# A change to a kernel

A Trainium2 kernel in raw Bass. Each change is traced through the code before it is run; then its result is given, and at the end why.

## The inputs

From the reference program:

~~~python
kernel_name = 'mk_prb_d1_jaxref_r8_0e0523'
~~~

The reference program's inputs, by name, type and shape:

~~~text
L0_attn_x: float32 [32, 256, 128]
L0_attn_Wq: float32 [128, 128]
L0_attn_bq: float32 [128]
L0_attn_Wk: float32 [128, 128]
L0_attn_bk: float32 [128]
L0_attn_Wv: float32 [128, 128]
L0_attn_bv: float32 [128]
L0_attn_Wl: float32 [128, 128]
L0_attn_bl: float32 [128]
L0_attn_Wo: float32 [128, 128]
L0_attn_bo: float32 [128]
L0_ffn_gate_w: float32 [128, 8]
L0_ffn_gate_b: float32 [8]
L0_ffn_w1: float32 [8, 128, 512]
L0_ffn_b1: float32 [8, 512]
L0_ffn_w2: float32 [8, 512, 128]
L0_ffn_b2: float32 [8, 128]
L0_ffn_ln_g: float32 [128]
L0_ffn_ln_b: float32 [128]
~~~

## The kernel

This version passes the check below. Parts that the changes do not touch are left out, as marked.

~~~python
from contextlib import ExitStack
import numpy as np
import concourse.bass as bass
from concourse import mybir
from concourse.alu_op_type import AluOpType as ALU
F32 = mybir.dt.float32
F32R = mybir.dt.float32r
I32 = mybir.dt.int32
ACT = mybir.ActivationFunctionType
AX = mybir.AxisListType
P = 128
D = 128
SEQ = 256
BLK = 512
T = BLK // P
H = 16
HD = D // H
PL = H // 4
E = 8
FF = 512
FC = FF // P
# ... lines 22 to 25 left out
NB = 16
NT = NB * T
TS = 2 * P
GROUPS = ((0, 16), (16, 32), (48, 16))
# ... lines 30 to 37 left out
SHARE = (0, 6, 6, 6, 5, 7, 7, 7, 7, 7, 7, 7, 7, 6, 0, 0)
FIRST = tuple(sum(SHARE[:b]) for b in range(NB + 1))
assert FIRST[NB] == NTILE and TILE0[1] in FIRST
W2, B1, B2, REC = 0, FF, FF + FC, FF + FC + D
WB, XB, YB = 4, 6, 4
PSLOTS = 4
UNITS = H
# ... lines 45 to 64 stand in the diff
    return range(FIRST[b], FIRST[b + 1])
def group_of(q):
    return sum(q >= t for t in TILE0) - 1
# ... lines 68 to 82 stand in the diff
    x_all = x.rearrange("(b s) (p u) d -> p (b s) (u d)", s=2, u=2)
    out_blk = out.rearrange("(b s) (p u) d -> b p s (u d)", s=2, u=2)
    with ExitStack() as ctx:
# ... lines 86 to 89 left out
        def sem(name):
            return ctx.enter_context(nc.semaphore(name))
# ... lines 92 to 95 left out
        m_dram = dram("m_dram", [2, H // 2, BLK])
        o_dram = dram("o_dram", [4, 32, PL, BLK])
        r_dram = dram("r_dram", [PL * 4, BLK])
        wrec = dram("wrec", [E, P, REC])
# ... lines 100 to 111 left out
        gb_bc = sb("gb_bc", [P, E])
# ... lines 113 to 115 left out
        ident = sb("ident", [P, P])
        tri, ones = sb("tri", [P, P]), sb("ones", [P, P])
        before = sb("before", [P, E, E])
# ... lines 119 to 126 left out
        xTf = sb("xTf", [P, 2, BLK])
# ... lines 128 to 131 left out
        mx = sb("mx", [P, T, H])
        mT = sb("mT", [H // 2, 2, BLK], F32R)
# ... lines 134 to 154 left out
        xg = sb("xg", [P, XB, 2, D])
        xgT = sb("xgT", [P, 2, TS])
# ... lines 157 to 162 left out
        s_ps = ps("s_ps", [P, 2, 2, BLK])
        c_ps = ps("c_ps", [P, 2, BLK])
        ab_ps = ps("ab_ps", [P, 2, BLK])
        a_ps, b_ps = ab_ps[:, 0, :], ab_ps[:, 1, :]
# ... lines 167 to 171 left out
        w_first, w_in, wrec_stored = sem("w_first"), sem("w_in"), sem("wrec_stored")
        small_ready, const_ready, pool_const, dve_const = sem("small_ready"), sem("const_ready"), sem("pool_const"), sem("dve_const")
# ... lines 174 to 176 left out
        ln1_step, rstd_ready, nmr_ready = sem("ln1_step"), sem("rstd_ready"), sem("nmr_ready")
        xn_ready, zeroed = sem("xn_ready"), [sem("zeroed0"), sem("zeroed1")]
        turned, xTf_ready, logits_ready = sem("turned"), sem("xTf_ready"), sem("logits_ready")
        z_ready, route_step, route_ps = sem("z_ready"), sem("route_step"), sem("route_ps")
        ranks_ready, counts_ready = sem("ranks_ready"), sem("counts_ready")
        te_ready, dest_ready = sem("te_ready"), sem("dest_ready")
        cleared = [sem(f"cleared{i}") for i in range(2)]
        sent = [sem(f"sent{g}") for g in range(NG)]
        gexp_ready, gates_step = sem("gexp_ready"), sem("gates_step")
        xT_ps_ready, xT_step = sem("xT_ps_ready"), sem("xT_step")
        q_ps_ready, k_ps_ready, v_ps_ready = sem("q_ps_ready"), sem("k_ps_ready"), sem("v_ps_ready")
        q_split, k_split, v_ready = sem("q_split"), sem("k_split"), sem("v_ready")
        strips_set, strips_stored = sem("strips_set"), sem("strips_stored")
        q_stored, k_stored, qk_loaded = sem("q_stored"), sem("k_stored"), sem("qk_loaded")
        max_scored, soft_scored, max_done = sem("max_scored"), sem("soft_scored"), sem("max_done")
        mT_ps_ready, mT_ready, m_stored = sem("mT_ps_ready"), sem("mT_ready"), sem("m_stored")
        m_loaded = [sem("m_loaded0"), sem("m_loaded1")]
        exp_done, av_done = sem("exp_done"), sem("av_done")
        o_out, o_stored = sem("o_out"), sem("o_stored")
        num_loaded, den_loaded = sem("num_loaded"), sem("den_loaded")
        recip_done, r_stored, r_loaded = sem("recip_done"), sem("r_stored"), sem("r_loaded")
        num_ready, wo_ps_ready = sem("num_ready"), sem("wo_ps_ready")
        x_in, xres_ready, base_ready = sem("x_in"), sem("xres_ready"), sem("base_ready")
        w_loaded = [sem(f"w_loaded{i}") for i in range(WB)]
        xg_loaded = [sem(f"xg_loaded{i}") for i in range(XB)]
        xg_ps_ready, xgT_ready = sem("xg_ps_ready"), sem("xgT_ready")
        up_done, gelu_done, down_done, y_done = sem("up_done"), sem("gelu_done"), sem("down_done"), sem("y_done")
        y_stored = [sem(f"y_stored{i}") for i in range(YB)]
        gathered = [sem("gathered0"), sem("gathered1")]
        mix_step, mixed, rstd2_ready = sem("mix_step"), sem("mixed"), sem("rstd2_ready")
# ... lines 207 to 213 left out
        def _(sp):
# ... lines 215 to 217 left out
            def load_x(k):
                sp.dma_start(xn[:, 16 * k:16 * k + 16, :].rearrange("p (s u) d -> p s (u d)", u=2),
                             x_all[:, 8 * k:8 * k + 8, :]).then_inc(x_all_in[k - 1], 16)
# ... lines 221 to 251 left out
            def store_q(b):
                sp.wait_ge(q_split, 2 * b + 2)
                if b > 0:
                    sp.wait_ge(qk_loaded, 32 * b)
                store_hl(q_dram, q_hl, (0, 0, 1), q_stored)
# ... lines 257 to 259 left out
            def load_qk(b):
                sp.wait_ge(q_stored, 48 * b + 48)
                sp.wait_ge(k_stored, 48 * b + 48)
                for strips, src in ((Qs, q_dram), (Ks, k_dram)):
                    sp.dma_start(strips[:, b % 2, :, :].bitcast(F32), src.rearrange("j r g n -> (j r) g n")).then_inc(qk_loaded, 16)
            def store_m(b, side):
                sp.wait_ge(mT_ready, 2 * b + side + 1)
                sp.dma_start(m_dram[side], mT[:, side, :].bitcast(F32)).then_inc(m_stored, 16)
            def load_m(b, side):
                sp.wait_ge(m_stored, 32 * b + 16 * side + 16)
                planes = slice(side * PL // 2, (side + 1) * PL // 2)
                sp.dma_start(Qs[24:P:32, b % 2, planes, :].bitcast(F32),
                             m_dram[side].rearrange("(g j) n -> j g n", j=4)).then_inc(m_loaded[side], 16)
            def store_o(b, side):
                sp.wait_ge(o_out, PL * b + 2 * side + 2)
                planes = slice(side * PL // 2, (side + 1) * PL // 2)
# ... lines 276 to 282 left out
            def store_r(b):
                sp.wait_ge(recip_done, b + 1)
                sp.dma_start(r_dram.rearrange("h (a c) -> (h a) c", a=8), den_c[:, :]).then_inc(r_stored, 16)
            def load_r(b):
                sp.wait_ge(r_stored, 16 * b + 16)
                sp.dma_start(rden[:, :], r_dram.unsqueeze(0).broadcast_to((HD, PL * 4, BLK))).then_inc(r_loaded, 16)
            def load_residual(b):
                if b > 0:
                    sp.wait_ge(base_ready, b)
                sp.dma_start(xres[:, :, :].rearrange("p (s u) d -> p s (u d)", s=2), x_blk[b]).then_inc(x_in, 16)
# ... lines 293 to 295 left out
            def max_half(b):
                qs = tiles_of(b)
# ... lines 298 to 305 stand in the diff
                        store_m(b, 1)
                    if i <= len(qs) - 1:
                        after_tile(qs[i - 1])
                    if i == mt0 + 1:
                        load_m(b, 0)
                    if i == RECIP_AT and b > 0:
# ... lines 312 to 334 stand in the diff
                sp.dma_start(dst, src).then_inc(w_first, 16)
            for dst, src in ((gw_sb[:, :], gate_w), (gb_bc[:, :], gate_b.partition_broadcast(P)),
                             (raw[:, 5, :], bl.partition_broadcast(P)), (b2_sb[:, :], b2t),
# ... lines 338 to 353 stand in the diff
            for q in range(WB):
                load_w(q)
            soft_half(0)
            for q in range(XB):
# ... lines 358 to 373 left out
        def _(pool):
# ... lines 375 to 392 left out
            def rstd_of(b):
                pool.wait_ge(ln1_step, b * LN1 + 3)
                if b >= 4:
                    pool.wait_ge(xn_ready, b - 3)
                nc.gpsimd.tensor_tensor(rstd[:, b % 4, :], vare[:, b % 4, :], half[:, 0:T], ALU.pow).then_inc(rstd_ready, 1)
# ... lines 398 to 430 left out
            def finish_block(c):
# ... lines 432 to 436 left out
                nc.gpsimd.tensor_tensor(fin[:, c % FINS, :, :], fin[:, c % FINS, :, :], xn[:, c * T:c * T + T, :],
                                        ALU.add).then_inc(fin_step, 1)
# ... lines 439 to 442 left out
            def send_some(n, batch):
                for i in range(n):
                    send(next(sends))
                    if batch is not None and i < 4:
                        rstd_of(4 * batch + i)
            def work(part, b):
# ... lines 449 to 455 stand in the diff
                    residual(b - 1)
# ... lines 457 to 463 stand in the diff
                    gather(FIRST_GATHER[part, b])
                    gather(FIRST_GATHER[part, b] + 1)
                for c in COMBINE.get((part, b), ()):
                    rstd2_of(c)
                    gather_next(c)
# ... lines 469 to 475 stand in the diff
            finish_block(NB - 2)
            residual(NB - 1)
            weigh_num(NB - 1)
            finish_block(NB - 1)
        @block.scalar
        def _(act):
# ... lines 482 to 489 left out
            act.dma_start(xs_dram[0].rearrange("(p n u) d -> p n (u d)", p=P, u=PIECE // D),
                          zero_src[0].unsqueeze(1).broadcast_to((P, pieces[0], PIECE))).then_inc(cleared[0], 16)
# ... lines 492 to 494 left out
                              zero_src[1]).then_inc(cleared[1], 16)
# ... lines 496 to 502 stand in the diff
                act.dma_start(wrec[e, :, W2:B1].rearrange("p (c d) -> p c d", c=FC),
                              w2[e].rearrange("(c p) d -> p c d", p=P)).then_inc(wrec_stored, 16)
            def ln1_apply(b):
                act.wait_ge(nmr_ready, b + 1)
                for i in range(T):
                    t = T * b + i
                    last = nc.scalar.activation(xn[:, t, :], xn[:, t, :], ACT.Identity, bias=nmr[:, b % 4, i:i + 1],
                                                scale=rstd[:, b % 4, i:i + 1])
                last.then_inc(xn_ready, 1)
            def take_xTf(b):
# ... lines 513 to 524 stand in the diff
                    act.wait_ge(down_done, q - 1)
                for c in range(FC):
                    if c % 2 == 0:
                        act.wait_ge(up_done, 2 * q + c // 2 + 1)
                    nc.scalar.activation(h[:, q % 2, c, :], c_ps[:, c // 2, c % 2 * TS:(c % 2 + 1) * TS], ACT.Gelu,
                                         bias=rec_buf[:, q % WB, B1 + c:B1 + c + 1]).then_inc(gelu_done, 1)
            def softmax_exp(b, n):
                act.wait_ge(soft_scored, b * UNITS + n + 1)
                if n % 2 == 0 and b * UNITS + n >= PSLOTS:
                    act.wait_ge(av_done, b * PAIRS + (n - PSLOTS) // 2 + 1)
# ... lines 535 to 567 stand in the diff
                    nc.scalar.activation(dm[:, t0:t0 + n], dm[:, t0:t0 + n], ACT.Exp, scale=1.0 / TEMP).then_inc(gexp_ready, 1)
            ln1_apply(0)
            ln1_apply(1)
            take_xTf(0)
            ln1_apply(2)
            take_xTf(1)
# ... lines 574 to 579 stand in the diff
        @block.vector
        def _(dve):
# ... lines 582 to 601 left out
            def setup_c():
                dve.wait_ge(setup_pe, 2)
                nc.vector.tensor_copy(wk_hi[:, :], c_ps[:, 1, 0:D])
                nc.vector.tensor_copy(wv_hi[:, :], c_ps[:, 1, D:2 * D]).then_inc(split_step, 1)
# ... lines 606 to 608 left out
                nc.vector.tensor_copy(v_bias[:, :], c_ps[:, 0, 0:D])
                nc.vector.tensor_tensor(cols[:, 3:4], c_ps[:, 0, D:D + 1], cols[:, 2:3], ALU.add).then_inc(small_ready, 1)
            def setup_d():
                dve.wait_ge(w_in, W_SMALL)
# ... lines 613 to 618 stand in the diff
                if b < 4:
                    dve.wait_ge(x_blk_in[b], 16)
                else:
                    dve.wait_ge(x_all_in[b // 4 - 1], 16)
                for t in range(T):
                    last = nc.vector.bn_stats(stats[:, t, :], xn[:, T * b + t, :])
                last.then_inc(ln1_step, 1)
                dve.wait_ge(ln1_step, b * LN1 + 1)
                nc.vector.memset(pause[:, :], 0.0)
                for t in range(T):
                    last = nc.vector.bn_aggr(mv[:, b % 4, t, :], stats[:, t, :])
                last.then_inc(ln1_step, 1)
                dve.wait_ge(ln1_step, b * LN1 + 2)
                if b >= 4:
                    dve.wait_ge(rstd_ready, b - 3)
                nc.vector.tensor_scalar(vare[:, b % 4, :], mv[:, b % 4, :, 1], EPS, None, ALU.add).then_inc(ln1_step, 1)
            def ln1_nmr(b):
                dve.wait_ge(rstd_ready, b + 1)
                if b >= 4:
                    dve.wait_ge(xn_ready, b - 3)
                nc.vector.scalar_tensor_tensor(nmr[:, b % 4, :], mv[:, b % 4, :, 0], -1.0, rstd[:, b % 4, :],
                                               ALU.mult, ALU.mult).then_inc(nmr_ready, 1)
# ... lines 641 to 646 stand in the diff
                nc.vector.tensor_tensor(z[:, T * b:T * b + T, :], a_ps[:, 0:T * E].rearrange("p (t e) -> p t e", e=E),
                                        gb_bc[:, :].unsqueeze(1).broadcast_to((P, T, E)), ALU.add).then_inc(z_ready, 1)
            def pick(g, vals, m, sel):
                t0, n = GROUPS[g]
# ... lines 651 to 748 left out
            def take_v(b):
                dve.wait_ge(v_ps_ready, b + 1)
                if b >= 2:
                    dve.wait_ge(av_done, PAIRS * (b - 1))
                nc.vector.tensor_tensor(V1[:, b % 2, :, :, 0:HD], b_ps.rearrange("p (t h d) -> p t h d", t=T, h=H),
                                        v_bias[:, :].rearrange("p (h d) -> p h d", h=H).unsqueeze(1).broadcast_to((P, T, H, HD)),
                                        ALU.add).then_inc(v_ready, 1)
            def take_max(b, n, banks):
                g, j, s = unit(n)
                dve.wait_ge(max_scored, b * UNITS + max_order(b).index(n) + 1)
# ... lines 759 to 769 stand in the diff
                    dve.wait_ge(y_stored[q % YB], 16 * (q // YB))
                nc.vector.tensor_tensor(ysb[:, q % YB, :, :], b_ps[:, 0:TS].rearrange("p (u d) -> p u d", u=2),
                                        rec_buf[:, q % WB, B2:REC].unsqueeze(1).broadcast_to((P, 2, D)),
                                        ALU.add).then_inc(y_done, 1)
            def take_o(b, g):
# ... lines 775 to 777 left out
                nc.vector.tensor_copy(o_sb[:, g, :], a_ps).then_inc(o_out, 1)
            def recip(b):
                dve.wait_ge(den_loaded, 16 * PL * (b + 1))
                nc.vector.reciprocal(den_c[:, :], den_c[:, :]).then_inc(recip_done, 1)
# ... lines 782 to 786 left out
            def mix(c, part):
# ... lines 788 to 801 left out
                if part == 2:
# ... lines 803 to 812 left out
                    nc.vector.tensor_scalar(vare2[:, c % 2, :], mv2[:, c % 2, :, 1], EPS, None, ALU.add).then_inc(mix_step, 1)
            def normalize(c):
                dve.wait_ge(rstd2_ready, c + 1)
                for t in range(T):
                    last = nc.vector.tensor_scalar(fin[:, c % FINS, t, :], fin[:, c % FINS, t, :], mv2[:, c % 2, t, 0:1],
                                                   rstd2[:, c % 2, t:t + 1], ALU.subtract, ALU.mult)
                last.then_inc(fin_norm, 1)
            def max_half(b):
                qs = tiles_of(b)
                cs = COMBINE.get(("M", b), ())
                units = own_units(b)
# ... lines 824 to 829 stand in the diff
                            ln1_nmr(4 * batch + i - 1)
                        if 4 <= i < 7:
                            take_z(4 * batch + i - 4)
                    if b == 0:
# ... lines 834 to 836 left out
                            split_q(1)
# ... lines 838 to 852 stand in the diff
                        take_y(qs[i - 1])
                    if batch is not None:
                        for j in ((0, 1), (2, 3))[i] if i < 2 else ():
                            ln1_stats(4 * batch + j)
# ... lines 857 to 871 left out
                if batch is not None:
# ... lines 873 to 889 stand in the diff
                        if n == Q_AT:
                            split_q(b + 2)
                        if n == K_AT:
                            split_k(b + 2)
                    if n == WO_AT and b > 0:
                        attn_add(b - 1)
# ... lines 896 to 903 stand in the diff
            ln1_stats(0)
            ln1_stats(1)
            ln1_nmr(0)
# ... lines 907 to 911 left out
            ln1_nmr(3)
            take_xT(0)
            setup_c()
# ... lines 915 to 927 stand in the diff
                soft_half(b)
            for c in COMBINE[("S", NB - 1)]:
                normalize(c)
# ... lines 931 to 933 left out
        def _(pe):
# ... lines 935 to 938 left out
            def setup_b():
# ... lines 940 to 943 left out
                nc.tensor.transpose(a_ps[:, D:2 * D], raw[:, 2, :], ident[:, :]).then_inc(setup_pe, 1)
                pe.wait_ge(dve_const, 4)
# ... lines 946 to 948 left out
                nc.tensor.matmul(c_ps[:, 0, D:D + 1], raw[:, 4, :], cols[:, 1:2], start=True, stop=True).then_inc(setup_pe, 1)
            def turn_b2():
                pe.wait_ge(w_in, W_SMALL)
                pe.wait_ge(small_ready, 1)
                nc.tensor.transpose(c_ps[0:E, 1, 0:D], b2_sb[:, :], ident[:, :]).then_inc(setup_pe, 1)
# ... lines 954 to 970 stand in the diff
                pe.wait_ge(xTf_ready, b + 1)
                pe.wait_ge(*a_free)
                for t in range(T):
                    last = nc.tensor.matmul(a_ps[:, t * E:(t + 1) * E], xTf[:, b % 2, t * P:(t + 1) * P], gw_sb[:, :], start=True, stop=True)
                last.then_inc(logits_ready, 1)
                return z_ready, b + 1
            def count_slots(g, bank, free):
                pe.wait_ge(ranks_ready, g + 1)
                pe.wait_ge(*free)
# ... lines 980 to 998 left out
            def make_k(b, b_free):
                pe.wait_ge(xT_step, 2 * b + 2)
                pe.wait_ge(*b_free)
                split_product(b_ps, wk_hi[:, :], wk_lo[:, :], xT[:, 0, :], xT[:, 1, :]).then_inc(k_ps_ready, 1)
                return k_split, 2 * b + 2
            def make_v(b, b_free):
                pe.wait_ge(*b_free)
                for t in range(T):
                    tok = slice(t * P, (t + 1) * P)
                    last = split_product(b_ps[:, tok], xT[:, 0, tok], xT[:, 1, tok], wv_hi[:, :], wv_lo[:, :])
                last.then_inc(v_ps_ready, 1)
                return v_ready, b + 1
            def attn_out(b, b_free):
                pe.wait_ge(num_ready, b + 1)
                pe.wait_ge(*b_free)
                for t in range(T):
                    last = nc.tensor.matmul(b_ps[:, t * D:(t + 1) * D], num[:, t * P:(t + 1) * P], wo_sb[:, :],
# ... lines 1016 to 1026 stand in the diff
                g, j, s = unit(n)
                if n == 0:
                    pe.wait_ge(qk_loaded, 32 * b + 32)
                for u in range(2):
                    for d in range(2):
                        rows = slice(32 * (j + d), 32 * (j + d) + 24)
                        last = nc.tensor.matmul(banks[:, d, u * SEQ:(u + 1) * SEQ],
                                                Qs[rows, b % 2, g, s * SEQ + u * P:s * SEQ + (u + 1) * P],
                                                Ks[rows, b % 2, g, s * SEQ:(s + 1) * SEQ], start=True, stop=True)
                last.then_inc(max_scored, 1)
            def soft_scores(b, n):
# ... lines 1038 to 1040 left out
                if n == UNITS // 2:
# ... lines 1042 to 1049 stand in the diff
                        last = nc.tensor.matmul(s_ps[:, n % 2, d, u * SEQ:(u + 1) * SEQ],
                                                Ks[rows, b % 2, g, s * SEQ + u * P:s * SEQ + (u + 1) * P],
                                                Qs[rows, b % 2, g, s * SEQ:(s + 1) * SEQ], start=True, stop=True)
                last.then_inc(soft_scored, 1)
            def weigh(b, m, a_free):
                g, s = m // 2, m % 2
                if s == 0:
                    pe.wait_ge(*a_free)
                pe.wait_ge(exp_done, b * UNITS + 2 * m + 2)
                for u in range(2):
                    for j in range(4):
                        rows = slice(32 * j, 32 * j + 2 * HD)
                        last = nc.tensor.matmul(a_ps[rows, s * SEQ:(s + 1) * SEQ], V1[:, b % 2, 2 * s + u, 4 * j + g, :],
                                                prob[:, (2 * m + j // 2) % PSLOTS, j % 2, u * SEQ:(u + 1) * SEQ],
# ... lines 1064 to 1076 stand in the diff
                for c in range(FC):
                    if c_free is not None:
                        if c == 0:
                            pe.wait_ge(*c_free)
                    elif c % 2 == 0:
                        pe.wait_ge(gelu_done, FC * (q - 1) + c + 2)
                    last = nc.tensor.matmul(c_ps[:, c // 2, c % 2 * TS:(c % 2 + 1) * TS], w1_buf[:, q % WB, c * P:(c + 1) * P],
                                            xgT[:, q % 2, :], start=True, stop=True)
                    if c % 2 == 1:
                        last.then_inc(up_done, 1)
# ... lines 1087 to 1096 left out
            def max_half(b, a_free, b_free):
                qs = tiles_of(b)
                k = len(qs)
                units = own_units(b)
# ... lines 1101 to 1106 stand in the diff
                    if b == 0:
# ... lines 1108 to 1110 left out
                            b_free = make_q(1, b_free)
# ... lines 1112 to 1131 stand in the diff
                        if 3 <= i < 7:
                            a_free = logits(4 * batch + i - 3, a_free)
                        if 2 <= i < 6:
                            b_free = turn_x(4 * batch + i - 2, b_free)
                    if i == 4 and g is not None:
# ... lines 1137 to 1166 stand in the diff
                        if n == Q_AT:
                            b_free = make_q(b + 2, b_free)
                        if n == K_AT:
# ... lines 1170 to 1175 stand in the diff
            turn_x(0, s_free)
# ... lines 1177 to 1192 stand in the diff
            attn_out(NB - 1, b_free)
# ... lines 1194 to 1222 left out
~~~

## The check

Each version is built for the chip and then run in the instruction-level simulator with its race detector on. The run must end, and the outputs must be finite and agree with the reference within bounds. A version can fail by a data race, a semaphore race, a deadlock, NaN or inf, wrong values, a read of memory that it has not written, or a refusal by the build. The simulator fills memory that was never written with NaN and refuses most reads of bytes that still belong to an earlier tile.

## Change 1, to the kernel above

~~~diff
--- before.py
+++ after.py
@@ -45,20 +45,20 @@
 PAIRS = UNITS // 2
 FINS = 4
 STEPS = 7
-PAIR_AT, FIRST_PAIR_AT = (0, 2, 3, 4, 5), (0, 0, 1, 1, 2, 2, 3, 3)
+PAIR_AT, FIRST_PAIR_AT = (0, 2, 3, 4, 5), (0, 1, 2, 2, 3, 3, 4, 4)
 RECIP_AT = 3
-EARLY = (0, 1, 2, 3, 4, 5)
-EARLY_AT = (1, 4, 7, 8, 11, 12)
-V_AT, TURN_AT, Q_AT, K_AT, WO_AT = 1, 3, 6, 9, 12
+LAST = NB - 2
+EARLY, EARLY_AT = (0, 2, 4, 1, 3, 5), (1, 3, 5, 8, 10, 12)
+V_AT, TURN_AT, Q_AT, K_AT, WO_AT = 0, 2, 6, 9, 12
 XG_AT, UP_AT = 14, 15
-LN_IN = {0: 1, 1: 2, 3: 3}
+LN_IN = {1: 2, 3: 3}
 ROUTE_IN = {2: 1, 4: 2}
 GATES_IN = {0: 0, 2: 1, 4: 2}
 SLOTS = (0, 1, 0)
 COMBINE = {("M", 6): (0,), ("M", 7): (1,), ("M", 8): (2,), ("M", 9): (3,),
-           ("M", 11): (4, 5), ("M", 12): (6, 7), ("M", 13): (8, 9),
-           ("M", 14): (10, 11), ("S", 14): (12,), ("M", 15): (13,), ("S", 15): (14, 15)}
-MIX_AT = (((2, 6, 9),), ((0, 1, 2), (6, 8, 10)))
+           ("M", 11): (4, 5), ("S", 11): (6,), ("M", 12): (7, 8), ("S", 12): (9,), ("M", 13): (10, 11),
+           ("S", 14): (12, 13), ("S", 15): (14, 15)}
+MIX_AT = {("S", 11): ((4, 7, 11),), ("S", 12): ((4, 7, 11),), ("S", 14): ((3, 5, 7), (9, 11, 13)), ("S", 15): ((0, 1, 2), (6, 8, 10))}
 SEND = {("S", 2): 8, ("M", 3): 8, ("S", 3): 8, ("M", 4): 8, ("S", 5): 6, ("S", 6): 5, ("S", 7): 5}
 FIRST_GATHER = {("M", 5): 0, ("S", 10): 4}
 def tiles_of(b):
@@ -68,15 +68,20 @@
 def group_of_block(b):
     return sum(b * T >= t for t, _ in GROUPS) - 1
 def mt_at(b):
-    return (3, 5) if b == 0 else (2, 6)
+    return (4, 5) if b == 0 else (2, 6)
 def unit(n):
     return n // 4, n % 2 * 2, n // 2 % 2
 def own_units(b):
     first, steps = (0, FIRST_PAIR_AT) if b == 0 else (len(EARLY), PAIR_AT)
     assert first + 2 * len(steps) == UNITS
-    return {at: [first + 2 * i for i in range(len(steps)) if steps[i] == at] for at in steps}
+    return {at: [first + 2 * i for i in range(len(steps)) if steps[i] == at] for at in steps} if b < LAST else {}
+def early_units(b):
+    if b >= NB:
+        return {}
+    return dict(zip(EARLY_AT, EARLY)) if b < LAST else {n: n ^ 1 for n in range(UNITS)}
 def max_order(b):
-    return list(range(UNITS)) if b == 0 else [*EARLY, *range(len(EARLY), UNITS)]
+    early = [] if b == 0 else list(early_units(b).values())
+    return early + [n for n in range(UNITS) if n not in early]
 def build(nc, x, wq, bq, wk, bk, wv, bv, wl, wlp, bl, blp, wo, bo, gate_w, gate_b, w1, b1t, w2, b2t,
           ln_g, ln_b, out):
     x_blk = x.rearrange("(b s) (p u) d -> b p s (u d)", s=2, u=2)
@@ -298,8 +303,12 @@
                 mt0, mt1 = mt_at(b)
                 if b > 0:
                     store_o(b - 1, 1)
+                if b >= LAST:
+                    store_m(b, 1)
+                    load_m(b, 1)
+                if b > 0:
                     load_num(b - 1)
-                for i in range(1, STEPS):
+                for i in range(1, STEPS if b < LAST else 0):
                     if i == mt0:
                         store_m(b, 0)
                     if i == mt1:
@@ -312,23 +321,31 @@
                         store_r(b - 1)
                     if i == RECIP_AT + 1 and b > 0:
                         load_r(b - 1)
-                load_m(b, 1)
+                if b < LAST:
+                    load_m(b, 1)
             def soft_half(b):
                 qs = tiles_of(b)
                 if len(qs):
                     after_tile(qs[-1])
+                if b >= LAST:
+                    store_r(b - 1)
+                    load_r(b - 1)
                 for c in COMBINE.get(("S", b - 1), ()):
                     store_out(c)
-                load_residual(b)
+                if b + 2 < NB:
+                    store_q(b + 2)
                 store_o(b, 0)
                 if b + 2 < NB:
-                    store_q(b + 2)
                     store_k(b + 2)
+                load_residual(b)
                 if FIRST[b + 1] == TILE0[1]:
                     for q in range(TILE0[1], TILE0[1] + XB):
                         load_xg(q)
                 for c in COMBINE.get(("M", b), ()):
                     store_out(c)
+                if LAST <= b + 1 < NB:
+                    store_m(b + 1, 0)
+                    load_m(b + 1, 0)
             for b in range(4):
                 load_first_x(b)
             for dst, src in ((raw[:, 0, :], wq), (raw[:, 1, :], wk), (raw[:, 4, :], wlp), (cols[:, 0:1], bq)):
@@ -338,16 +355,15 @@
                              (res_bias[:, :], bo.partition_broadcast(P)), (raw[:, 6, :], ln_b.partition_broadcast(P)),
                              (wo_sb[:, :], wo), (lng_bc[:, :], ln_g.partition_broadcast(P))):
                 sp.dma_start(dst, src).then_inc(w_in, 16)
+            load_x(1)
             store_q(0)
             store_k(0)
             sp.wait_ge(strips_stored, 32)
             load_qk(0)
-            load_x(1)
             sp.wait_ge(dve_const, 5)
             sp.dma_start(wrec[:, :, B2:REC], b2_rows[:, :].unsqueeze(1).broadcast_to((E, P, D))).then_inc(wrec_stored, 16)
             store_q(1)
             store_k(1)
-            load_qk(1)
             max_half(0)
             load_x(2)
             sp.wait_ge(wrec_stored, WREC_DMAS)
@@ -449,7 +465,7 @@
                 earlier = ("S", b - 1) if part == "M" else ("M", b)
                 batch = LN_IN.get(b) if part == "M" else None
                 n = SEND.get((part, b), 0)
-                if batch is not None and not n and b > 0:
+                if batch is not None and not n:
                     for i in range(4):
                         rstd_of(4 * batch + i)
                 if part == "M" and b > 0:
@@ -457,7 +473,7 @@
                 for c in COMBINE.get(earlier, ()):
                     finish_block(c)
                 send_some((n + 1) // 2, batch)
-                if part == "M" and b > 0:
+                if part == ("M" if b < LAST else "S") and b > 0:
                     weigh_num(b - 1)
                 send_some(n // 2, None)
                 if (part, b) in FIRST_GATHER:
@@ -469,7 +485,9 @@
             for b in range(4):
                 rstd_of(b)
             nc.gpsimd.memset(zero_src[1], 0.0).then_inc(zeroed[1], 1)
-            send_some(GROUPS[0][1], LN_IN[0])
+            for b in range(4, 8):
+                rstd_of(b)
+            send_some(GROUPS[0][1], None)
             for b in range(NB):
                 work("M", b)
                 work("S", b)
@@ -496,7 +514,8 @@
             def load_qk(b):
                 act.wait_ge(q_stored, 48 * b + 48)
                 act.wait_ge(k_stored, 48 * b + 48)
-                act.wait_ge(soft_scored, UNITS * (b - 1))
+                if b >= 2:
+                    act.wait_ge(soft_scored, UNITS * (b - 1))
                 for strips, src in ((Qs, q_dram), (Ks, k_dram)):
                     act.dma_start(strips[:, b % 2, :, :].bitcast(F32), src.rearrange("j r g n -> (j r) g n")).then_inc(qk_loaded, 16)
             def store_record(e):
@@ -513,12 +532,17 @@
                 act.wait_ge(turned, b + 1)
                 if b >= 2:
                     act.wait_ge(logits_ready, b - 1)
-                nc.scalar.copy(xTf[:, b % 2, :], s_ps[:, b // 2, b % 2, :] if b < 4 else b_ps).then_inc(xTf_ready, 1)
-            def take_xg(q, bank):
+                nc.scalar.copy(xTf[:, b % 2, :], s_ps[:, b // 2 % 2, b % 2, :] if b < 8 else b_ps).then_inc(xTf_ready, 1)
+            def take_xg(q):
                 act.wait_ge(xg_ps_ready, q + 1)
                 if q >= 2:
                     act.wait_ge(up_done, 2 * (q - 1))
-                nc.scalar.copy(xgT[:, q % 2, :], bank[:, 0:TS]).then_inc(xgT_ready, 1)
+                nc.scalar.copy(xgT[:, q % 2, :], a_ps[:, 0:TS]).then_inc(xgT_ready, 1)
+            def take_first_xg(q):
+                act.wait_ge(xg_ps_ready, q + 2)
+                if q >= 2:
+                    act.wait_ge(up_done, 2 * q)
+                nc.scalar.copy(xgT[:, :, :], b_ps.rearrange("p (a n) -> p a n", a=2)).then_inc(xgT_ready, 2)
             def gelu(q):
                 act.wait_ge(w_loaded[q % WB], 32 * (q // WB + 1))
                 if q >= 2:
@@ -535,33 +559,33 @@
                 nc.scalar.activation(prob[:, n % PSLOTS], s_ps[:, n % 2], ACT.Exp, scale=SCALE).then_inc(exp_done, 1)
             def max_half(b):
                 qs = tiles_of(b)
-                if b > 0 and b + 1 < NB:
-                    load_qk(b + 1)
+                batch = LN_IN.get(b)
+                if b == 0:
+                    for e in range(E):
+                        store_record(e)
+                    act.dma_start(wrec[:, :, B1:B2].rearrange("e p c -> p e c"),
+                                  b1t.rearrange("p (e c) -> p e c", e=E)).then_inc(wrec_stored, 16)
+                    load_qk(1)
                 for i in range(STEPS):
-                    if b == 0 and 0 < i < 5:
-                        store_record(2 * i - 2)
-                        store_record(2 * i - 1)
                     if b in (1, 2) and 0 < i < 6:
                         clear_piece(5 * b + i - 6)
-                    if b in LN_IN and 3 <= i < 7:
-                        take_xTf(4 * LN_IN[b] + i - 3)
-                    if b in LN_IN and 1 <= i < 5:
-                        ln1_apply(4 * LN_IN[b] + i - 1)
+                    if batch is not None and 3 <= i < 7:
+                        take_xTf(4 * batch + i - 3)
+                    if batch is not None and 2 <= i < 6:
+                        ln1_apply(4 * batch + i - 2)
                     if i < len(qs):
                         gelu(qs[i])
                         if 0 < i < len(qs) - 1:
-                            take_xg(qs[i + 1], a_ps)
-                if b == 0:
-                    act.dma_start(wrec[:, :, B1:B2].rearrange("e p c -> p e c"),
-                                  b1t.rearrange("p (e c) -> p e c", e=E)).then_inc(wrec_stored, 16)
+                            take_xg(qs[i + 1])
+                    if i == 2 and b > 0 and b + 1 < NB:
+                        load_qk(b + 1)
             def soft_half(b):
-                ahead_of = tiles_of(b + 1) if b + 1 < NB else ()
                 if b == 0:
                     act.wait_ge(cleared[0], 16)
                 for n in range(UNITS):
                     softmax_exp(b, n)
-                    if n in (XG_AT, UP_AT) and len(ahead_of):
-                        take_xg(ahead_of[n - XG_AT], b_ps)
+                    if n == XG_AT and b + 1 < NB and SHARE[b + 1]:
+                        take_first_xg(FIRST[b + 1])
                 if b in GATES_IN:
                     act.wait_ge(gates_step, 4 * GATES_IN[b] + 1)
                     t0, n = GROUPS[GATES_IN[b]]
@@ -574,6 +598,14 @@
             ln1_apply(3)
             take_xTf(2)
             take_xTf(3)
+            ln1_apply(4)
+            ln1_apply(5)
+            take_xTf(4)
+            ln1_apply(6)
+            take_xTf(5)
+            ln1_apply(7)
+            take_xTf(6)
+            take_xTf(7)
             for b in range(NB):
                 max_half(b)
                 soft_half(b)
@@ -613,6 +645,7 @@
                 dve.wait_ge(small_ready, 1)
                 nc.vector.tensor_tensor(v_bias[:, :], v_bias[:, :], raw[:, 5, :], ALU.add)
                 nc.vector.tensor_tensor(res_bias[:, :], res_bias[:, :], raw[:, 6, :], ALU.add)
+            def take_b2():
                 dve.wait_ge(setup_pe, 3)
                 nc.vector.tensor_copy(b2_rows[:, :], c_ps[0:E, 1, 0:D]).then_inc(dve_const, 1)
             def ln1_stats(b):
@@ -641,6 +674,10 @@
             def take_first_z():
                 dve.wait_ge(logits_ready, 4)
                 nc.vector.tensor_tensor(z[:, 0:16, :], c_ps[:, 0, 0:16 * E].rearrange("p (t e) -> p t e", e=E),
+                                        gb_bc[:, :].unsqueeze(1).broadcast_to((P, 16, E)), ALU.add).then_inc(z_ready, 4)
+            def take_second_z():
+                dve.wait_ge(logits_ready, 8)
+                nc.vector.tensor_tensor(z[:, 16:32, :], c_ps[:, 1, 0:16 * E].rearrange("p (t e) -> p t e", e=E),
                                         gb_bc[:, :].unsqueeze(1).broadcast_to((P, 16, E)), ALU.add).then_inc(z_ready, 4)
             def take_z(b):
                 dve.wait_ge(logits_ready, b + 1)
@@ -759,11 +796,11 @@
                 nc.vector.tensor_reduce(mx[:, 2 * s:2 * s + 2, 4 * g + j:4 * g + j + 2].rearrange("p u j -> p j u"),
                                         banks.rearrange("p j (u k) -> p j u k", u=2),
                                         axis=AX.X, op=ALU.max).then_inc(max_done, 1)
-            def take_mT(b, side):
+            def take_mT(b, side, bank):
                 dve.wait_ge(mT_ps_ready, 2 * b + side + 1)
                 if b > 0:
                     dve.wait_ge(m_stored, 32 * b)
-                nc.vector.tensor_copy(mT[:, side, :], b_ps[0:H // 2, :]).then_inc(mT_ready, 1)
+                nc.vector.tensor_copy(mT[:, side, :], bank[0:H // 2, :]).then_inc(mT_ready, 1)
             def take_y(q):
                 dve.wait_ge(down_done, q + 1)
                 if q >= YB:
@@ -824,6 +861,11 @@
                 g = ROUTE_IN.get(b)
                 batch = LN_IN.get(b)
                 mt0, mt1 = mt_at(b)
+                if b >= LAST:
+                    take_mT(b, 1, a_ps)
+                    for c in COMBINE.get(("S", b - 1), ()):
+                        normalize(c)
+                    return
                 for i in range(STEPS):
                     if batch is not None:
                         if 1 <= i < 5:
@@ -838,15 +880,17 @@
                         if i == 2:
                             split_k(1)
                     if i == mt0:
-                        take_mT(b, 0)
+                        take_mT(b, 0, b_ps)
                     if i == mt1:
-                        take_mT(b, 1)
+                        take_mT(b, 1, a_ps)
                     for n in units.get(i, ()):
                         take_max(b, n, s_ps[:, 0])
                         take_max(b, n + 1, s_ps[:, 1])
                     if i == 0:
                         for c in COMBINE.get(("S", b - 1), ()):
                             normalize(c)
+                        if b == 0:
+                            take_second_z()
                     if i == RECIP_AT and b > 0:
                         recip(b - 1)
                     if 0 < i < len(qs):
@@ -873,17 +917,20 @@
                     take_z(4 * batch + 3)
             def soft_half(b):
                 cs = COMBINE.get(("S", b), ())
+                early = early_units(b + 1)
                 if SHARE[b]:
                     take_y(FIRST[b + 1] - 1)
                 if b - 1 in GATES_IN:
                     gate_values(GATES_IN[b - 1])
                 for n in range(UNITS):
-                    if n in EARLY_AT and b + 1 < NB:
-                        take_max(b + 1, EARLY[EARLY_AT.index(n)], c_ps)
+                    if n == V_AT and b + 1 < NB:
+                        take_v(b + 1)
+                    if n in early:
+                        take_max(b + 1, early[n], c_ps)
                     if n % 4 == 3:
                         take_o(b, n // 4)
-                    if n == V_AT and b + 1 < NB:
-                        take_v(b + 1)
+                    if n == RECIP_AT and b >= LAST:
+                        recip(b - 1)
                     if b + 2 < NB:
                         if n == TURN_AT:
                             take_xT(b + 2)
@@ -896,8 +943,10 @@
                     if n == 5:
                         for c in COMBINE.get(("M", b), ()):
                             normalize(c)
+                    if n == XG_AT and LAST <= b + 1 < NB:
+                        take_mT(b + 1, 0, b_ps)
                     for k, c in enumerate(cs):
-                        at = MIX_AT[len(cs) - 1][k]
+                        at = MIX_AT["S", b][k]
                         if n in at:
                             mix(c, at.index(n))
             setup_a()
@@ -915,13 +964,20 @@
             split_q(0)
             split_k(0)
             setup_d()
+            for b in range(4, 8):
+                ln1_stats(b)
+            ln1_nmr(4)
+            ln1_nmr(5)
             take_first_z()
             route_first(0)
+            ln1_nmr(6)
+            ln1_nmr(7)
             route_second(0)
             route_ranks(0)
             take_counts(0)
             route_places(0)
             gate_gap(0)
+            take_b2()
             take_v(0)
             for b in range(NB):
                 max_half(b)
@@ -954,17 +1010,21 @@
             def turn_x(b, b_free):
                 pe.wait_ge(xn_ready, b + 1)
                 pe.wait_ge(*b_free)
-                bank = s_ps[:, b // 2, b % 2, :] if b < 4 else b_ps
+                bank = s_ps[:, b // 2 % 2, b % 2, :] if b < 8 else b_ps
                 for t in range(T):
                     last = nc.tensor.transpose(bank[:, t * P:(t + 1) * P], xn[:, b * T + t, :], ident[:, :])
                 last.then_inc(turned, 1)
                 return xTf_ready, b + 1
             def first_logits(b):
-                pe.wait_ge(small_ready, 1)
+                if b < 4:
+                    pe.wait_ge(small_ready, 1)
+                else:
+                    pe.wait_ge(dve_const, 5)
                 pe.wait_ge(w_in, W_SMALL)
                 pe.wait_ge(xTf_ready, b + 1)
                 for t in range(T):
-                    last = nc.tensor.matmul(c_ps[:, 0, (b * T + t) * E:(b * T + t + 1) * E], xTf[:, b % 2, t * P:(t + 1) * P],
+                    at = (b % 4 * T + t) * E
+                    last = nc.tensor.matmul(c_ps[:, b // 4, at:at + E], xTf[:, b % 2, t * P:(t + 1) * P],
                                             gw_sb[:, :], start=True, stop=True)
                 last.then_inc(logits_ready, 1)
             def logits(b, a_free):
@@ -1016,11 +1076,11 @@
                                             start=True, stop=True)
                 last.then_inc(wo_ps_ready, 1)
                 return base_ready, b + 1
-            def make_mT(b, side, b_free):
+            def make_mT(b, side, bank, free):
                 pe.wait_ge(max_done, b * UNITS + (side + 1) * UNITS // 2)
-                pe.wait_ge(*b_free)
+                pe.wait_ge(*free)
                 for t in range(T):
-                    last = nc.tensor.transpose(b_ps[0:H // 2, t * P:(t + 1) * P], mx[:, t, side * H // 2:(side + 1) * H // 2], ident[:, :])
+                    last = nc.tensor.transpose(bank[0:H // 2, t * P:(t + 1) * P], mx[:, t, side * H // 2:(side + 1) * H // 2], ident[:, :])
                 last.then_inc(mT_ps_ready, 1)
                 return mT_ready, 2 * b + side + 1
             def max_scores(b, n, banks):
@@ -1042,8 +1102,10 @@
                     pe.wait_ge(m_loaded[1], b * 16 + 16)
                 if n >= 2:
                     pe.wait_ge(exp_done, b * UNITS + n - 1)
+                elif b < LAST:
+                    pe.wait_ge(max_done, b * UNITS + UNITS - 1 + n)
                 else:
-                    pe.wait_ge(max_done, b * UNITS + UNITS - 1 + n)
+                    pe.wait_ge(exp_done, (b - 1) * UNITS + UNITS - 1 + n)
                 for u in range(2):
                     for d in range(2):
                         rows = slice(32 * (j + d), 32 * (j + d) + 25)
@@ -1064,13 +1126,22 @@
                                                 start=u == 0, stop=u == 1)
                 last.then_inc(av_done, 1)
                 return o_out, b * PL + g + 1
-            def turn_xg(q, bank, free):
+            def turn_xg(q, a_free):
                 pe.wait_ge(xg_loaded[q % XB], 16 * (q // XB + 1))
-                pe.wait_ge(*free)
+                pe.wait_ge(*a_free)
                 for u in range(2):
-                    last = nc.tensor.transpose(bank[:, u * P:(u + 1) * P], xg[:, q % XB, u, :], ident[:, :])
+                    last = nc.tensor.transpose(a_ps[:, u * P:(u + 1) * P], xg[:, q % XB, u, :], ident[:, :])
                 last.then_inc(xg_ps_ready, 1)
                 return xgT_ready, q + 1
+            def turn_first_xg(q, b_free):
+                pe.wait_ge(*b_free)
+                for i in (q, q + 1):
+                    pe.wait_ge(xg_loaded[i % XB], 16 * (i // XB + 1))
+                    for u in range(2):
+                        at = (i % 2 * 2 + u) * P
+                        last = nc.tensor.transpose(b_ps[:, at:at + P], xg[:, i % XB, u, :], ident[:, :])
+                    last.then_inc(xg_ps_ready, 1)
+                return xgT_ready, q + 2
             def up(q, c_free):
                 pe.wait_ge(xgT_ready, q + 1)
                 pe.wait_ge(w_loaded[q % WB], 32 * (q // WB + 1))
@@ -1101,6 +1172,8 @@
                 g = ROUTE_IN.get(b)
                 batch = LN_IN.get(b)
                 mt0, mt1 = mt_at(b)
+                if b >= LAST:
+                    return make_mT(b, 1, a_ps, a_free), b_free
                 for i in range(STEPS):
                     if 0 < i < k:
                         up(qs[i], None)
@@ -1112,20 +1185,20 @@
                         if i == 2:
                             b_free = make_k(1, b_free)
                     if i == mt0:
-                        b_free = make_mT(b, 0, b_free)
+                        b_free = make_mT(b, 0, b_ps, b_free)
                     if i == mt1:
-                        b_free = make_mT(b, 1, b_free)
+                        a_free = make_mT(b, 1, a_ps, a_free)
                     for n in units.get(i, ()):
                         for m in (n, n + 1):
                             if b > 0 and m < len(EARLY) + 2:
                                 pe.wait_ge(exp_done, (b - 1) * UNITS + UNITS - 1 + m % 2)
                             elif b == 0 and m < 2:
-                                pe.wait_ge(xTf_ready, 4)
+                                pe.wait_ge(xTf_ready, 8)
                             else:
                                 pe.wait_ge(max_done, b * UNITS + m - 1)
                             max_scores(b, m, s_ps[:, m % 2])
                     if 0 < i < k - 1:
-                        a_free = turn_xg(qs[i + 1], a_ps, a_free)
+                        a_free = turn_xg(qs[i + 1], a_free)
                     if 0 < i < k:
                         b_free = down(qs[i - 1], b_free)
                     if batch is not None:
@@ -1137,30 +1210,32 @@
                         a_free = count_slots(g, a_ps, a_free)
                 return a_free, b_free
             def soft_half(b, a_free, b_free):
+                early = early_units(b + 1)
                 soft_scores(b, 0)
                 soft_scores(b, 1)
-                ahead_of = tiles_of(b + 1) if b + 1 < NB else ()
+                first_tile = FIRST[b + 1] if b + 1 < NB and SHARE[b + 1] else None
                 if SHARE[b]:
                     b_free = down(FIRST[b + 1] - 1, b_free)
                 for n in range(UNITS):
                     if n + 2 < UNITS:
                         soft_scores(b, n + 2)
-                    if n in EARLY_AT and b + 1 < NB:
-                        at = EARLY_AT.index(n)
+                    if n in early:
+                        at = max_order(b + 1).index(early[n])
                         if at:
                             pe.wait_ge(max_done, (b + 1) * UNITS + at)
-                        elif FIRST[b + 1]:
+                        elif b == 0:
+                            pe.wait_ge(z_ready, 8)
+                        else:
                             pe.wait_ge(gelu_done, FC * FIRST[b + 1])
-                        max_scores(b + 1, EARLY[at], c_ps)
-                    if n == XG_AT and len(ahead_of):
-                        b_free = turn_xg(ahead_of[0], b_ps, b_free)
-                    if n == UP_AT and len(ahead_of):
-                        b_free = turn_xg(ahead_of[1], b_ps, b_free)
-                        up(ahead_of[0], (max_done, (b + 1) * UNITS + len(EARLY)))
+                        max_scores(b + 1, early[n], c_ps)
+                    if n == XG_AT and first_tile is not None:
+                        b_free = turn_first_xg(first_tile, b_free)
+                    if n == UP_AT and first_tile is not None:
+                        up(first_tile, (max_done, (b + 1) * UNITS + len(EARLY)))
+                    if n == V_AT and b + 1 < NB:
+                        b_free = make_v(b + 1, b_free)
                     if n % 2 == 1:
                         a_free = weigh(b, n // 2, a_free)
-                    if n == V_AT and b + 1 < NB:
-                        b_free = make_v(b + 1, b_free)
                     if b + 2 < NB:
                         if n == TURN_AT:
                             b_free = make_xT(b + 2, b_free)
@@ -1170,6 +1245,8 @@
                             b_free = make_k(b + 2, b_free)
                     if n == WO_AT and b > 0:
                         b_free = attn_out(b - 1, b_free)
+                    if n == XG_AT and LAST <= b + 1 < NB:
+                        b_free = make_mT(b + 1, 0, b_ps, b_free)
                 return a_free, b_free
             b_free = make_xT(0, (dve_const, 1))
             s_free = (dve_const, 1)
@@ -1177,16 +1254,24 @@
             turn_x(1, s_free)
             setup_b()
             b_free = make_q(0, b_free)
-            b_free = make_k(0, b_free)
             turn_x(2, s_free)
             first_logits(0)
+            b_free = make_k(0, b_free)
             turn_x(3, s_free)
             first_logits(1)
             first_logits(2)
             first_logits(3)
             turn_b2()
+            turn_x(4, (xTf_ready, 1))
+            turn_x(5, (xTf_ready, 2))
             a_free = count_slots(0, a_ps, (dve_const, 4))
             b_free = make_v(0, b_free)
+            first_logits(4)
+            turn_x(6, (xTf_ready, 3))
+            first_logits(5)
+            turn_x(7, (xTf_ready, 4))
+            first_logits(6)
+            first_logits(7)
             for b in range(NB):
                 a_free, b_free = max_half(b, a_free, b_free)
                 a_free, b_free = soft_half(b, a_free, b_free)
~~~

### Trace

1. Hunks in order.
- Constants: `FIRST_PAIR_AT`, `LAST = NB - 2` = 14, `EARLY`, `EARLY_AT`, `V_AT`, `TURN_AT`, `LN_IN`, `COMBINE`, and `MIX_AT` now keyed by (part, block).
- Helpers: `mt_at`, `own_units`, `early_units`, `max_order`. From block 14 on, all 16 units are scored early, as `n ^ 1`.
- SP `max_half`/`soft_half`: `store_m`, `load_m`, `store_r`, `load_r` move for b >= 14; `store_q` goes before `store_o`.
- SP start: `load_x(1)` earlier, `load_qk(1)` removed.
- Pool: `rstd_of(4..7)` earlier; `weigh_num` moves for late blocks.
- ACT: `load_qk` guard; `take_xTf` banks for 8 blocks; `take_first_xg` copies two tiles; `store_record` calls and `load_qk(1)` at the start of block 0; other `load_qk` at `i == 2`; `ln1_apply(4..7)`.
- DVE: `take_b2` split out, `take_second_z`, `take_mT` bank argument, early `take_max` by dict, startup LN for blocks 4..7.
- PE: `turn_x` banks, `first_logits(4..7)` into c_ps bank 1, `make_mT` bank, `soft_scores` wait, `turn_first_xg`, early `max_scores` by dict.

2. Startup, s_ps. `turn_x(4)` writes `s_ps[0,0]`, last used by block 0, and waits `(xTf_ready, 1)`. `turn_x(5)`, `(6)`, `(7)` wait 2, 3, 4 for banks [0,1], [1,0], [1,1]. Each wait covers the previous copy out of that bank. `take_xTf(4)` overwrites `xTf[:,0]` after `logits_ready >= 3`, which is `first_logits(2)`. The first max scores wait `(xTf_ready, 8)`. Closed.

3. Startup, c_ps bank 1. `turn_b2` writes it after `small_ready`; `take_b2` reads it and brings dve_const to 5; `first_logits(4)` waits `(dve_const, 5)`. Can this lock? `take_b2` follows `take_counts(0)`, and PE issues `count_slots(0)` before `first_logits(4)`. `count_slots` needs ranks_ready, from DVE after `ln1_nmr(7)`, which needs rstd_ready 8 from Pool and xn_ready 4 from ACT's `ln1_apply(3)`. None of those needs `first_logits(4)`. On PE, `turn_x(5)` needs xn_ready 6, hence `ln1_nmr(5)`, which DVE issues before `take_first_z`. No cycle. `take_second_z` waits logits_ready 8, and the first early score of block 1 waits `(z_ready, 8)` = 4 + 4. Closed.

4. LN inputs for blocks 4..7. `ln1_stats(4)` waits `x_all_in[0]`, which `load_x(1)` now increments before SP's `store_q(0)`. rstd slot 0 is rewritten by `rstd_of(4)` after xn_ready 1, and nmr slot 0 by `ln1_nmr(4)` after xn_ready 1. Closed.

5. ACT `load_qk(1)` in block 0. It waits `q_stored` 96 and `k_stored` 96. SP's `store_q(1)` waits q_split 4 and qk_loaded 32, so block 0's increments of qk_loaded are complete before block 1's begin. `store_record` is a DMA with no wait. With `LN_IN.get(0)` None and `SHARE[0]` = 0, block 0's max part needs nothing further from ACT. Closed, for both deadlock and a mixed semaphore.

6. General early scoring, blocks 1..13. `early_units` gives {1:0, 3:2, 5:4, 8:1, 10:3, 12:5}. `max_order` is [0,2,4,1,3,5,6,...], so the waits on `max_done` at positions 1..5 and `take_max`'s `max_order(b).index(n) + 1` agree. The first unit issued is 0, so `if n == 0: pe.wait_ge(qk_loaded, 32 * b + 32)` comes before any read of the new strips. Closed for these blocks.

7. Early scoring for block 14, in `soft_half(13)`. `early_units(14)` is `{n: n ^ 1 ...}` = {0:1, 1:0, 2:3, ...}, and `max_order(14)` = [1,0,3,2,...]. At n = 0, PE has `early[0]` = 1 and `at` = 0. It runs `pe.wait_ge(gelu_done, FC * FIRST[14])`, then `max_scores(14, 1, c_ps)`. Inside, unit(1) gives g = 0, j = 2 × (1 % 2) = 2, s = 0. The `n == 0` test is false, so no wait on qk_loaded is made. The matmuls read `Qs[64:88, 0, 0, ...]` and `Ks[64:88, 0, 0, ...]`, and rows 96:120 for d = 1. Unit 0, with the wait for 480, comes only at n = 1.

8. Does another path order those reads after the DMA? The writer is ACT's `load_qk(14)`, issued in `max_half(13)` at `i == 2`, writing `strips[:, 0, :, :]` with all rows and planes and adding 32 to qk_loaded. Its completion shows only as qk_loaded 480.
- `gelu_done` and `exp_done` from ACT come after the DMA was issued, not after it landed. The Trainium skill's DMA page says only the full semaphore increment shows that data has landed; an engine's later instructions do not.
- `soft_scores(13, 0)` and its successors depend on block 13's max and m data. SP's printed `store_m`/`load_m` wait mT_ready and m_stored, neither fed by `load_qk(14)`.
- SP's `store_q(15)` does wait `qk_loaded, 32 * 15` = 480, but only after q_split 32. That split needs PE's `make_q(15)` at `Q_AT` = 6, later than n = 0.
- `store_q(14)` waited only 448.
Lines 1038 to 1040 of `soft_scores` are left out; that function serves block 13, whose own operands need at most 448. `max_scores` itself is printed whole.

9. So the read at n = 0 of `soft_half(13)` and the DMA write to the same SBUF bytes have nothing between them. A DMA that usually lands first does not order them. `soft_half(14)` repeats this for block 15 with `Qs[:, 1]`: unit 1 first, and the wait for 512 only on unit 0.

10. Remaining late-block moves. `make_mT(14, 0)` at n = 14 waits max_done 14·16 + 8, covering units 0..7 in the order 1,0,3,2,...,7,6. `make_mT(14, 1, a_ps)` waits for all 16. `soft_scores(14, 0)` and `(14, 1)` wait exp_done 13·16 + 15 and + 16, the last users of s_ps slots 0 and 1, since maxima now go through c_ps. Closed.

11. `recip(13)` moves to n = 3 of `soft_half(14)`. SP's `store_r(13)` and `load_r(13)` open its `soft_half(14)`, Pool's `weigh_num(13)` runs in `work("S", 14)`, and PE's `attn_out(13)` is at n = 12. The order is consistent, with no cycle in the printed lines.

12. `turn_first_xg(q)` transposes two tiles into b_ps at (i % 2) × 256. The FIRST values at the blocks using it are 0, 6, 12, 18, 23, 30, ...; 23 is odd, so tile 23 would land in the upper half and 24 in the lower. `take_first_xg` copies half a to `xgT[:, a]`, and `xgT[:, q % 2]` is what `up` reads, so parity matches. Its waits, xg_ps_ready q + 2 and up_done 2q, cover all earlier tiles. Closed.

13. Ranking. The missing `qk_loaded` wait ahead of unit 1 for block 14 holds on every schedule, because no chain of semaphores connects the two accesses. Nothing printed fails earlier. The forecast is a data race between ACT's strip load and PE's first early score of block 14.

Verdict before the run: it fails with a data race (chance of passing: 5 in 100).

### Result

The version failed with a semaphore race.

~~~text
SemaphoreRace: SP (I-98) waits for semaphore $157 m_stored >= 16, which can be met by SP (I-94) (incremented it to 16) and also by SP (I-96) (incremented it to 32): on hardware the wait may pass after either.
~~~

## Trying a fix

The message names `load_m(0, 0)`, whose wait for `m_stored` is 16. SP I-94 is then likely `store_m(0, 0)`, raising it to 16, and I-96 `store_m(0, 1)`, raising it to 32. Change 1 turned `mt_at(0)` from (3, 5) into (4, 5). At i = 5 SP now reaches `i == mt1` first and issues the second store, and only then `i == mt0 + 1` with the wait. Both stores are in flight, so a count of 16 may mix their increments. SP must issue that wait before the second store; swapping the branches supplies this and keeps the new schedule. Blocks 1 to 13 use (2, 6), and later blocks already wait first. Separately, steps 7 to 9 found unit 1 of blocks 14 and 15 scored before the `qk_loaded` wait; tying the wait to the first unit of `max_order(b)` supplies it.

~~~diff
--- before.py
+++ after.py
@@ -312,10 +312,10 @@
                     if i == mt0:
                         store_m(b, 0)
+                    if i == mt0 + 1:
+                        load_m(b, 0)
                     if i == mt1:
                         store_m(b, 1)
                     if i <= len(qs) - 1:
                         after_tile(qs[i - 1])
-                    if i == mt0 + 1:
-                        load_m(b, 0)
                     if i == RECIP_AT and b > 0:
                         store_r(b - 1)
@@ -1086,5 +1086,5 @@
             def max_scores(b, n, banks):
                 g, j, s = unit(n)
-                if n == 0:
+                if n == max_order(b)[0]:
                     pe.wait_ge(qk_loaded, 32 * b + 32)
                 for u in range(2):
~~~

The second store's increments now come after the wait for 16 in SP's order. The `qk_loaded` wait precedes unit 1 for blocks 14 and 15 and stays on unit 0 elsewhere. It cannot close a cycle: `load_qk(14)` needs stores from `soft_half(12)` and scores of block 12. Moving `load_m` ahead of `after_tile` adds no dependence on another engine. The larger risk is another fault hidden in the late-block moves or left-out lines. Chance of passing: 72 in 100.

The patched version passed the check.

The run confirms that issuing the wait for 16 ahead of block 0's second store cures the reported race; the patched version was not run on a chip. It gives up the overlap of block 0's two stores. "SP must issue that wait before the second store" is too strong: a semaphore per side in `store_m`, `load_m` and `take_mT` would also separate the counts. No run tested the `qk_loaded` hunk alone.

## Why change 1 failed

The rule that decides the case comes from the message, and the Trainium skill's DMA page agrees: with two DMAs in flight on one semaphore, a wait can pass before the earlier one has fully landed. Before the change `(3, 5)` protected these lines, with the first store at 3, the load at 4 and the second store at 5. A chip could load stale `m_dram[0]` bytes; not run.

The trace in hindsight. Step 1 listed `mt_at`, but no later step ran block 0 with `return (4, 5) if b == 0 else (2, 6)`. Step 10 treated only the late blocks' maxima moves, and step 13 then claimed "Nothing printed fails earlier", which was false. It was assumed that moving mt0 by one step left SP's order alone. The order of the unchanged branches in SP's loop had to be read with adjacent values. The collision falls in block 0, long before block 13.

The missing `qk_loaded` wait of steps 7 to 9 is a real gap in the printed `max_scores`. The patched version replaces the guard `if n == 0` with `if n == max_order(b)[0]`, so it no longer has the gap. That race would come later and was not reported; that it alone would have failed is not run.

To carry over. When a change moves the step at which a DMA is issued, list per block the order of stores and waits on each shared semaphore, and check that every increment which an intermediate count leaves out is ordered after the wait for that count, or after the increments that it counts.
